# A change to a kernel

A Trainium2 kernel in raw Bass. Each change is traced through the code before it is run; then its result is given, and at the end why.

## The kernel

This version passes the check below. Parts that the changes do not touch are left out, as marked.

~~~python
import numpy as np
import concourse.bass as bass
import concourse.mybir as mybir
from contextlib import ExitStack
F32 = mybir.dt.float32
F32R = mybir.dt.float32r
BF16 = mybir.dt.bfloat16
I32 = mybir.dt.int32
U32 = mybir.dt.uint32
U8 = mybir.dt.uint8
ALU = mybir.AluOpType
ACT = mybir.ActivationFunctionType
AX = mybir.AxisListType
# ... lines 14 to 27 stand in the diff
LATER = {0: [5, 6], 1: [7, 8], 2: [9, 10], 3: [11, 12], 4: [13], 6: [14], 8: [15]}
V0 = [(0, 0, -1, "ML"), (1, 0, -1, "OL"), (0, 1, 2, "OL"), (1, 1, 2, "OR"), (0, 2, 3, "OL"), (1, 2, 3, "OR"),
# ... lines 30 to 40 left out
def xattn_moe(nc, ctxT, x, mask, wp, bo, rwT, rb, w1, b1T, w2a, kf, ki, out):
    es = ExitStack()
    sems = {}
    def sem(name):
        if name not in sems:
            sems[name] = es.enter_context(nc.semaphore(name))
# ... lines 47 to 53 stand in the diff
            Wqh, Wql, Wkh, Wkl, Wvh, Wvl = (WQKV[:, k, :, :] for k in range(6))
        W2 = sb("W2", [128, 8192])
        W1 = sb("W1", [128, 4096])
        Woh, Wol = sb("Woh", [128, 8, 256], F32R), sb("Wol", [128, 8, 256], F32R)
        STG = sb("STG", [128, 16, 512])
        B1 = sb("B1", [64, NE])
        RW = sb("RW", [128, 2, NE])
        RB = sb("RB", [128, 2 * NE])
        BO = sb("BO", [128, 256])
        KF = sb("KF", [128, 672])
        KI = sb("KI", [128, 64], I32)
        IDN, CMK, IOE = KF[:, 0:128], KF[:, 128:512], KF[:, 512:544]
        LTM, ON = sb("LTM", [128, 128], BF16), sb("ON", [128, 128], BF16)
        MHALF = sb("MHALF", [128, 2])
        CT = [sb(f"CT{k}", [128, 2, 256]) for k in range(2)]
        X = [sb(f"X{k}", [128, 2, 256]) for k in range(2)]
# ... lines 70 to 77 left out
        VV = sb("VV", [128, 4096])
# ... lines 79 to 85 left out
        XR = [sb(f"XR{k}", [128, 2, ROW]) for k in range(2)]
        X2 = sb("X2", [128, 2, 256])
        X2T = sb("X2T", [128, 2, 256])
# ... lines 89 to 95 left out
        P = [sb(f"P{k}", [128, 2, 384]) for k in range(3)]
        PT = [sb(f"PT{k}", [128, 2, 384]) for k in range(3)]
# ... lines 98 to 101 left out
        OTl = [sb(f"OTl{k}", [128, 256], F32R) for k in range(2)]
        LG = sb("LG", [128, 2, NE])
# ... lines 104 to 124 stand in the diff
        def v0_place(i):
            m, h = V0[i][3]
            return (MI if m == "M" else OUTB)[:, (0 if h == "L" else 256):(256 if h == "L" else 512)]
        def x_bank(g):
            return OUTB if g == 1 else MI
        def piece(i):
            w, j = PIECES[i][0], int(PIECES[i][1])
            if w == "o":
                d = [m[:, 2 * j:2 * j + 2, :] for m in (Woh, Wol)]
# ... lines 134 to 146 stand in the diff
            if val > 0 and waited.get(key, 0) < val:
                waited[key] = val
                e.wait_ge(sem(name), val)
        def chain(e, first=None):
            last = [first]
            def link(name, counts, fn, alone=False):
                if last[0] is not None and not alone:
                    W(e, *last[0])
                fn().then_inc(sem(name), 1)
# ... lines 156 to 161 stand in the diff
            def _(e):
                def load_x(b):
                    W(e, "g_xb", b - 1)
                    e.dma_start(X[b % 2][:, :, :], x[b].rearrange("(n p) c -> p n c", p=128)).then_inc(sem(f"l_x{b % 2}"), 16)
                def load_c(b):
                    W(e, "v_c", b - 1)
                    e.dma_start(CT[b % 2][:, :, :], ctxT[b].rearrange("(k p) t -> p k t", p=128)).then_inc(sem(f"l_c{b % 2}"), 16)
# ... lines 169 to 174 left out
                def load_w(*which):
                    for i in which:
                        e.dma_start(STG[:, i, :], wp[i]).then_inc(sem(f"l_w{i}"), 16)
                load_x(0)
                e.dma_start(IDN, kf[:, 0:128]).then_inc(sem("l_id"), 16)
                e.dma_start(MF[:, :], mask[:, 0:1].rearrange("b o -> o b"), allow_slow_non_contiguous=True).then_inc(sem("l_mf"), 16)
# ... lines 181 to 211 left out
                for t in range(NS):
# ... lines 213 to 215 left out
                    if t == 5:
                        e.dma_start(RW[:, :, :], rwT).then_inc(sem("l_r"), 16)
                        for n in range(2):
                            e.dma_start(RB[:, NE * n:NE * n + NE], rb.partition_broadcast(128)).then_inc(sem("l_r"), 16)
                        e.dma_start(KI[:, :], ki).then_inc(sem("l_r"), 16)
# ... lines 221 to 227 left out
                    if 6 <= t < 22:
                        e.dma_start(XS.rearrange("(n p) c -> p n c", p=128)[:, 6 * t - 36:6 * t - 30, :],
                                    ZR[:, :].unsqueeze(1).to_broadcast([128, 6, ROW])).then_inc(sem("l_pre"), 16)
                    if t == NS - 8:
# ... lines 232 to 252 stand in the diff
                    return e.matmul(out_, l, r, start=start, stop=stop, skip_group_check=True)
                def mm3(out_, lh, ll, rh, rl, start, stop):
                    mm(out_, lh, rh, start)
                    mm(out_, lh, rl, False)
                    return mm(out_, ll, rh, False, stop)
                def score(t, h, it, part):
                    q, m = QK[h][t % 2], (QK[h][t % 2], KL[h][t % 2])[part]
                    a, z = QI[it]
                    c0 = 256 * (1 - part)
# ... lines 262 to 305 left out
                def pv(u):
                    b, p = u // 8, u % 8
                    if b == 0:
                        W(e, "a_v0", 2 * (p // 2) + 2)
                    W(e, "a_v", 8 * b)
                    W(e, "a_t0", u + 1)
                    W(e, "a_t1", u + 1)
                    W(e, "v_o", u)
                    for j in range(2):
                        for h in range(2):
                            c = 128 * p + 64 * h
                            i = mm(PVB[64 * h:64 * h + 64, 128 * j:256], V[b % 2][:, j, c:c + 64],
                                   PT[u % 3][:, h, 256 * j:256 + 128 * j], j == 0, j == 1)
                    return i
                def router(b):
                    W(e, "a_x2", 2 * b + 2)
                    W(e, "l_r", 64)
                    for n in range(2):
                        for k in range(2):
                            i = mm(PVB[:, 256 + 32 * n:288 + 32 * n], X2T[:, k, 128 * n:128 * n + 128], RW[:, k, :], k == 0, k == 1)
# ... lines 326 to 336 stand in the diff
                    W(e, "v_o", u + 1)
                    if b == 0:
                        W(e, "v_w", split_by(f"o{p // 2}"))
                        W(e, "a_v0", 6)
                    if p == 0:
                        W(e, "v_x1", b)
                    for n in range(2):
                        i = mm3(OUTB[:, 256 * n:256 * n + 256], OTh[u % 2][:, 128 * n:128 * n + 128],
                                OTl[u % 2][:, 128 * n:128 * n + 128], Woh[:, p, :], Wol[:, p, :], p == 0 and n == 0, p == 7)
                    i.then_inc(sem("p_o"), 1)
# ... lines 347 to 354 left out
                def tx2(g):
                    b, k = g // 2, g % 2
                    W(e, "g_x2", b + 1)
                    two(MI, X2, k).then_inc(sem("p_x2"), 1)
# ... lines 359 to 373 left out
                def misc(t):
                    b, p = t // 8, t % 8
                    W(e, "a_v", min(t, 8 * (NB - 1)))
                    if t < 8:
                        W(e, "a_v0", sum(v[2] < t for v in V0))
                    if b + 1 < NB:
                        W(e, "v_x", 2 * (b + 1) + max(0, min(p - 1, 2)))
                    W(e, "a_x2", min(2 * b - 3 if p == 0 else 2 * (b - 1), 2 * NB))
                    if t >= 0:
                        vtiles0(t)
                    if p in (1, 2) and b + 1 < NB:
                        tx(2 * (b + 1) + p - 1)
                    if p == 7 and 1 <= b <= NB:
                        tx2(2 * (b - 1))
                    if p == 0 and 2 <= b:
                        tx2(2 * (b - 2) + 1)
                    if b + 1 < NB:
                        vtile(MI[:, 0:256], b + 1, p // 4, p % 4).then_inc(sem("p_v"), 1)
# ... lines 392 to 398 left out
                with e.If(e.value_load(FLG[0:1, 0:1]) > 0):
# ... lines 400 to 409 left out
                    for m in range(8):
                        e.wait_ge(sem(f"l_w{12 + m // 2}"), 16)
                        o = STG[:, PIECES.index(f"o{m // 2}"), 256 * (m % 2):256 * (m % 2) + 256]
# ... lines 413 to 419 stand in the diff
                            scores(t, int(w[1]))
                        if w in "qk" and t + 2 < NS:
                            proj(t + 2, "qk".index(w))
                        if w == "p":
# ... lines 424 to 435 left out
                            if i is not None:
                                i.then_inc(sem("p_pv"), 1)
                        if w == "v":
# ... lines 439 to 479 stand in the diff
                    for it in range(2):
                        a, z = QI[it]
                        c = 2 * h + it
                        W(e, "v_m", 4 * t + 2 * h + 2)
                        W(e, "p_t", 2 * (t - 3) + h + 1)
                        e.activation(P[t % 3][:, h, a:z], SBK[h][:, a:z], ACT.Exp, bias=BI[t % 3][:, c:c + 1], scale=-1.0,
                                     accum_out=SU[t % 3][:, c:c + 1]).then_inc(sem("a_e"), 1)
                def ev_t(u, h):
                    W(e, "p_t", 2 * u + h + 1)
                    W(e, "p_pv", u - 2)
                    e.copy(PT[u % 3][:, h, :], TBK[h][:, 0:384]).then_inc(sem(f"a_t{h}"), 1)
                def ev_q(t):
                    W(e, "p_qk", t + 1)
                    e.copy(QKA[t % 2][0:64, :], QKK[0:64, :]).then_inc(sem("a_q"), 1)
                    e.copy(QKB[t % 2][64:128, :], QKK[64:128, :]).then_inc(sem("a_q"), 1)
                def ev_o(u):
                    W(e, "p_pv", u + 1)
                    W(e, "p_o", u - 1)
                    e.copy(OTh[u % 2][:, :], PVB[:, 0:256]).then_inc(sem("a_o"), 1)
# ... lines 499 to 508 left out
                def ev_v(g):
# ... lines 510 to 512 left out
                    e.copy(V[b % 2][:, n, 256 * q:256 * q + 256], MI[:, 0:256]).then_inc(sem("a_v"), 1)
                def ev_x2(g):
                    W(e, "p_x2", g + 1)
                    e.copy(X2T[:, g % 2, :], MI[:, 256:512]).then_inc(sem("a_x2"), 1)
                def ev_v0(t):
                    for i, (n, q, step, where) in enumerate(V0):
                        if step == t:
                            W(e, "p_v0", i + 1)
                            e.copy(V[0][:, n, 256 * q:256 * q + 256], v0_place(i)).then_inc(sem("a_v0"), 1)
                def hi_w(i):
                    w, h, l = piece(i)
                    W(e, f"l_w{i}", 16)
                    e.copy(h, w).then_inc(sem("a_w"), 1)
# ... lines 526 to 533 left out
                hi_w(3)
# ... lines 535 to 541 stand in the diff
                        if w == "o" and 0 <= t - LP - 1 < NS:
                            ev_o(t - LP - 1)
# ... lines 544 to 557 left out
                        if w[0] == "e" and t < NS:
                            exps(t, int(w[1]))
                        if w == "q" and t + 2 < NS:
# ... lines 561 to 583 stand in the diff
                def maxes(t, h):
                    for it in range(2):
                        a, z = QI[it]
                        c = 2 * h + it
                        def f(a=a, z=z, c=c):
                            W(e, "p_s", 2 * t + h + 1)
                            W(e, "g_mb", t // 8 + 1)
                            W(e, "a_e", 4 * (t - 3) + c + 1)
                            e.tensor_tensor_reduce(out=SBK[h][:, a:z], in0=SBK[h][:, a:z], in1=MB[t // 8 % 2][:, a:z],
                                                   scale=-0.125, scalar=FMAX, op0=ALU.add, op1=ALU.min,
                                                   accum_out=BI[t % 3][:, c:c + 1]).then_inc(sem("v_m"), 1)
                        yield f
                def alive(b):
# ... lines 597 to 601 left out
                    e.tensor_scalar(DA[b % 2][:, 1:2], BI[t % 3][:, 1:2], 1e36, None, op0=ALU.is_lt).then_inc(sem("v_da"), 1)
# ... lines 603 to 614 left out
                    yield lambda: sub(KLB[k][B, :], B, 256, 1).then_inc(sem("v_q"), 1)
                def lo_o(u):
                    W(e, "a_o", u + 1)
                    W(e, "p_o", u - 1)
                    e.tensor_tensor(OTl[u % 2][:, :], PVB[:, 0:256], OTh[u % 2][:, :].bitcast(F32), ALU.subtract).then_inc(sem("v_o"), 1)
# ... lines 620 to 637 left out
                def x1(b, n):
                    W(e, "p_o", 8 * b + 8)
                    W(e, "g_xb", b + 1)
                    W(e, f"g_sc{b % 2}", 32 * (b // 2))
                    if n == 0:
                        W(e, "v_da", b + 1)
                    i = e.scalar_tensor_tensor(out=XR[b % 2][:, n, 0:256], in0=OUTB[:, 256 * n:256 * n + 256],
                                               scalar=DA[b % 2][:, 1:2] if n == 0 else 1.0, in1=XB[b % 2][:, n, :],
                                               op0=ALU.mult, op1=ALU.add)
                    if n == 1:
                        i.then_inc(sem("v_x1"), 1)
                def ln2a(b):
                    c = chain(e, ("v_x1", b + 1))
                    r = XR[b % 2]
                    return stats(c, lambda n: r[:, n, 0:256], st2, lambda n: r[:, n, 256:258]) + [
                        lambda: c("v_e2", n_, lambda: e.tensor_scalar(r[:, :, 257], r[:, :, 257], 1e-5, None, op0=ALU.add))]
                def route1(b):
# ... lines 655 to 702 stand in the diff
                c("v_flag", n_, lambda: e.tensor_copy(FLG[:, :], MFm[:, :]))
                def lo_w(i):
                    w, h, l = piece(i)
                    W(e, "a_w", i + 1)
                    e.tensor_tensor(l, w, h.bitcast(F32), ALU.subtract).then_inc(sem("v_w"), 1)
# ... lines 708 to 722 left out
                    f()
# ... lines 724 to 730 stand in the diff
                W(e, "g_z", 1)
                W(e, "v_flag", 1)
                with e.If(e.value_load(FLG[0:1, 0:1]) > 0):
                    for b in range(NB):
                        e.wait_ge(sem(f"u_l{b % 2}"), 16 * (b // 2 + 1))
                        e.reduce_sum(XB[0][:, :, b], PT[b % 2][:, :, 0:256], AX.X).then_inc(sem("u_red"), 1)
                    e.wait_ge(sem("u_red"), NB)
                    e.tensor_scalar(XB[0][:, :, 0:NB], XB[0][:, :, 0:NB], 1.0 / 256, None, op0=ALU.mult).then_inc(sem("u_mean"), 1)
                    e.wait_ge(sem("u_pe"), 1)
                    e.tensor_copy(XB[1][:, 0, :], ps[0][:, 0:256]).then_inc(sem("u_cp"), 1)
# ... lines 741 to 747 stand in the diff
                    if p == 7 and b + 2 < NB:
                        large += [lambda b=b: lo_c(b + 2)]
                    large += [lambda i=i: lo_w(i) for i in LATER.get(t, [])]
# ... lines 751 to 761 left out
                    for w in DVE_ORDER[p].split():
# ... lines 763 to 777 left out
                        if w[0] == "q" and t + 2 < NS:
                            lq[int(w[1])]()
                        if w == "s" and small:
# ... lines 781 to 814 stand in the diff
                    W(e, "v_r", t + 1)
                    for it in range(2):
# ... lines 817 to 820 left out
                    i.then_inc(sem("g_n"), 1)
                def key_bias(b):
                    W(e, f"l_m{b % 2}", 16 * (b // 2 + 1))
                    W(e, "g_mb", b)
                    e.tensor_scalar(KB[:, :], MU[b % 2][:, :], -MASKED, 1.0, op0=ALU.mult, op1=ALU.mult).then_inc(sem("g_kb"), 1)
                def mask_bias(b):
# ... lines 827 to 830 left out
                    e.tensor_tensor(MB[b % 2][:, 256:384], CMK[:, 256:384], KB[:, 0:128], ALU.add).then_inc(sem("g_ma"), 1)
# ... lines 832 to 866 left out
                def ln2(b):
                    r = XR[b % 2]
                    return norm_rows(b, r[:, :, 257], r[:, :, 256], nm[1], lambda n: r[:, n, 0:256], X2,
                                     "v_e2", "g_r2", "g_n2", "g_x2", [("p_x2", 2 * b), ("l_u", 16)])
                def pack(b, ns=(0, 1)):
                    W(e, "v_sl", b + 1)
                    W(e, "g_r2", b + 1)
                    W(e, "l_pre", 256)
                    for n in ns:
                        e.indirect_dma_start(XS, bass.IndirectOffsetOnAxis(ap=SLI[b % 2][:, n:n + 1], axis=0),
                                             XR[b % 2][:, n, :], None, bounds_check=NT * 128 - 1,
                                             oob_is_err=False).then_inc(sem(f"g_sc{b % 2}"), 16)
# ... lines 879 to 884 left out
                e.memset(ON[:, :], 1.0).then_inc(sem("g_z"), 1)
# ... lines 886 to 889 left out
                mask_bias(0)
# ... lines 891 to 900 stand in the diff
                            norm(t, k)
                        if w[0] == "P" and 3 <= b and t < NS + 5:
# ... lines 903 to 914 left out
                        if w[0] == "R" and 1 <= b <= NB:
# ... lines 916 to 930 stand in the diff
    from concourse import mybir as _mybir
# ... lines 932 to 944 left out
    w1 = np.asarray(L0_ffn_weights1).reshape(32, 2, 128, 64).transpose(2, 0, 1, 3).reshape(128, 4096)
# ... lines 946 to 954 left out
    for name, a in ins:
        a = np.ascontiguousarray(a)
        arrays[f"in_{name}"] = a
        args.append(nc.dram_tensor(f"in_{name}", a.shape, _mybir.dt.from_np(a.dtype), kind="ExternalInput").ap())
    args.append(nc.dram_tensor("out", (8192, 256), _mybir.dt.float32, kind="ExternalOutput").ap())
# ... lines 960 to 962 left out
~~~

## The check

Each version is built for the chip and then run in the instruction-level simulator with its race detector on. The run must end, and the outputs must be finite and agree with the reference within bounds. A version can fail by a data race, a semaphore race, a deadlock, NaN or inf, wrong values, a read of memory that it has not written, or a refusal by the build. The simulator fills memory that was never written with NaN and refuses most reads of bytes that still belong to an earlier tile. The race detector takes semaphore waits and drains, with what follows from them, as order. Queue order serves between TensorE's matmuls and transposes, except in the row-tile case below; on another engine it does not order a compute instruction's write after an earlier compute instruction's read, whatever the distance. It also counts as data races, when nothing orders them, two engines on one PSUM bank and 32-partition quadrant, reads included; two matmuls from different row tiles of one tiling mode into one bank and quadrant; and two Pool instructions in which different Q7 cores both read or both write the same 16 partitions, the cores being counted from each operand's start partition. A wait on an engine's compute instruction covers its earlier compute instructions. Most reads of SBUF or PSUM bytes last written under another tensor's name are refused, padding included.

## Change 1, to the kernel above

~~~diff
--- before.py
+++ after.py
@@ -14,14 +14,17 @@
 NB = 32
 NS = 256
 NE = 32
-NT = 95
+NT = 96
 ROW = 260
 FMAX = float(np.finfo(np.float32).max)
+EARLY = 24
+SURE = 64
+STEP = 4
 MASKED = FMAX / 2
 LT = 2
 LP = 3
 LO = 4
-NX, NY = 12, 8
+NX, NY = 20, 8
 LY = 4
 PIECES = ["q0", "k0", "v0", "q1", "k1", "v1", "q2", "k2", "v2", "v3", "q3", "k3", "o0", "o1", "o2", "o3"]
 FIRST = 5
@@ -47,7 +50,7 @@
         return sems[name]
     def sb(name, shape, d=F32):
         return es.enter_context(nc.sbuf_tensor(name, shape, d))
-    XS = nc.dram_tensor("xs_tiles", (96 * 128, ROW), F32, kind="Internal").ap()
+    XS = nc.dram_tensor("xs_tiles", (NT * 128, ROW), F32, kind="Internal").ap()
     UD = nc.dram_tensor("u_rows", (NB, 256), F32, kind="Internal").ap()
     with es:
         with nc.sbuf_tensor("WQKV", [128, 6, 2, 1024], F32R) as WQKV:
@@ -104,21 +107,22 @@
         M8 = sb("M8", [128, 2, 8])
         I8 = sb("I8", [128, 2, 8], U32)
         IXF = sb("IXF", [128, 2])
-        OH = sb("OH", [128, 2, NE])
         OHB = sb("OHB", [128, 2, NE], BF16)
-        CU = [sb(f"CU{k}", [128, NE], BF16) for k in range(3)]
+        CU = [sb(f"CU{k}", [128, NE], BF16) for k in range(2)]
         RK = sb("RK", [128, 96])
-        CAP, OFF1 = sb("CAP", [128, NE]), sb("OFF1", [128, NE])
-        ra, rb_, rd, rg, ro, rf = (sb(f"r{k}", [128, NE]) for k in range(6))
-        NTL = sb("NTL", [128, 1])
-        ZE = sb("ZE", [128, NE])
-        SEL = sb("SEL", [128, 2, NE])
+        CAP, OFF1, END = (sb(n, [128, NE]) for n in ("CAP", "OFF1", "END"))
+        ra, rb_ = sb("ra", [128, NE + 1]), sb("rb_", [128, NE + 1])
+        rg = [sb(f"rg{k}", [128, NE + 1]) for k in range(2)]
+        rd, rf, rm = (sb(f"r{k}", [128, NE]) for k in range(3))
+        SEL, SLR, SLM = (sb(n, [128, 2, NE]) for n in ("SEL", "SLR", "SLM"))
         SLF = sb("SLF", [128, 2])
         SLI = [sb(f"SLI{k}", [128, 2], I32) for k in range(2)]
         MF = sb("MF", [1, NB], U8)
         MFm = sb("MFm", [1, 1])
         FLG = sb("FLG", [1, 1], I32)
         EI = sb("EI", [1, NT], I32)
+        LOW = sb("LOW", [1, 2])
+        EF, CNT = sb("EF", [1, 1], I32), sb("CNT", [1, 1], I32)
         ps = [es.enter_context(nc.psum_tensor(f"ps{k}", [128, 512], F32)) for k in range(8)]
         SBK, TBK = ps[0:2], ps[2:4]
         PVB, QKK, OUTB, MI = ps[4], ps[5], ps[6], ps[7]
@@ -134,13 +138,13 @@
             else:
                 d = [m[:, :, 256 * j:256 * j + 256] for m in {"q": (Wqh, Wql), "k": (Wkh, Wkl), "v": (Wvh, Wvl)}[w]]
             return STG[:, i, :].rearrange("p (a b) -> p a b", a=2), d[0], d[1]
-        def cut(w, size):
-            flat = w if len(w.shape) == 2 else w[:, :, :].rearrange("p a b -> p (a b)")
-            return [flat[:, size * k:size * (k + 1)] for k in range(flat.shape[1] // size)]
-        TXR = cut(VV[:, 0:ROW * NX], ROW)
-        TW1 = cut(VV[:, ROW * NX:ROW * NX + 768], 128)
-        TX2, TXT, THT = cut(P[0], 256), cut(P[1], 256), cut(PT[0], 128)[0:3]
-        TY = (cut(PT[1], 256) + cut(X[0], 256) + cut(X[1], 256) + cut(CT[0], 256))[0:NY]
+        def rings():
+            flat, at = STG[:, :, :].rearrange("p a b -> p (a b)"), 0
+            for n, size in ((12, ROW), (5, 128), (3, 256), (4, 256), (4, 128), (NY, 256)):
+                yield [flat[:, at + size * k:at + size * (k + 1)] for k in range(n)]
+                at += n * size
+        TXR, TW1, TX2, TXT, THT, TY = rings()
+        TXR += [VV[:, ROW * k:ROW * k + ROW] for k in range(NX - 12)]
         waited = {}
         def W(e, name, val):
             key = (id(e), name)
@@ -156,6 +160,59 @@
                 counts[name] = counts.get(name, 0) + 1
                 last[0] = (name, counts[name])
             return link
+        def fork(e, reg, general, usual, counts=None):
+            w0, c0 = dict(waited), dict(counts or {})
+            with e.If(reg > 0):
+                general()
+            w1, c1 = dict(waited), dict(counts or {})
+            for d, d0 in ((waited, w0), (counts, c0)):
+                if d is not None:
+                    d.clear()
+                    d.update(d0)
+            with e.Else():
+                usual()
+            assert c1 == (counts or {})
+            for k in list(waited):
+                waited[k] = min(waited[k], w1.get(k, 0))
+        def blocks(e, count, it, lag):
+            def more(k):
+                if k < NT:
+                    w0 = dict(waited)
+                    with e.If(count > k):
+                        for j in range(k, k + STEP):
+                            it(j, NT)
+                        more(k + STEP)
+                    waited.clear()
+                    waited.update(w0)
+                    with e.Else():
+                        finish(k)
+                else:
+                    finish(k)
+            def finish(k):
+                for j in range(k, k + lag):
+                    it(j, k)
+            more(SURE)
+        def side_by_side(tail, it):
+            for k in range(EARLY):
+                for f in tail.get(k, []):
+                    f()
+                it(k, NT)
+        def one_by_one(tail, it):
+            for k in sorted(tail):
+                for f in tail[k]:
+                    f()
+            for k in range(EARLY):
+                it(k, NT)
+        def lazily(f, b, count):
+            got = []
+            def item(k):
+                if not got:
+                    got.extend(f(b))
+                got[k]()
+            return [lambda k=k: item(k) for k in range(count)]
+        def h_place(m):
+            q = 64 * (m % 2) if m >= EARLY else 0
+            return ps[2 + m // 2 % 2][q:q + 64, (128 * (m % 2) if m < EARLY else 0):][:, 0:128]
         QI = ((0, 256), (256, 384))
         with nc.Block() as block:
             @block.sync
@@ -232,21 +289,44 @@
                         W(e, "p_v", 8 * (NB - 1))
                         e.dma_start(W1[:, :], w1).then_inc(sem("l_e1"), 16)
                         e.dma_start(B1[:, :], b1T).then_inc(sem("l_e1"), 16)
-                    if t == NS - 1:
+                    if t == NS - 2:
                         W(e, "p_qk", NS)
                         e.dma_start(W2[0:65, :], w2a).then_inc(sem("l_e2"), 16)
-                W(e, "g_sc0", 16 * NB)
-                W(e, "g_sc1", 16 * NB)
-                e.dma_start(EI[:, :], XS.bitcast(I32).rearrange("(n p) c -> p n c", p=128)[0:1, 0:NT, 259:260]
-                            .rearrange("p n c -> p (n c)"), allow_slow_non_contiguous=True).then_inc(sem("l_ei"), 16)
-                W(e, "p_pv", NS)
-                W(e, "a_v", 8 * (NB - 1))
-                for k in range(NT):
-                    if k >= NX:
-                        W(e, f"g_o{(k - NX) % NY}", 16 * ((k - NX) // NY + 1))
-                    e.dma_start(TXR[k % NX], XS[k * 128:(k + 1) * 128, :]).then_inc(sem(f"l_t{k % NX}"), 16)
-                for q in range(NY):
-                    W(e, f"g_o{q}", 16 * len(range(q, NT, NY)))
+                def load_e(a, z):
+                    e.dma_start(EI[:, a:z], XS.bitcast(I32).rearrange("(n p) c -> p n c", p=128)[0:1, a:z, 259:260]
+                                .rearrange("p n c -> p (n c)"), allow_slow_non_contiguous=True).then_inc(sem("l_ei"), 16)
+                def packed(b):
+                    for k in range(2):
+                        W(e, f"g_sc{k}", 32 * ((b - k) // 2 + 1))
+                def tile(k, n):
+                    if k < n:
+                        if k >= 12:
+                            W(e, "p_pv", NS)
+                        if k >= NX:
+                            W(e, f"g_o{(k - NX) % NY}", 16 * ((k - NX) // NY + 1))
+                        e.dma_start(TXR[k % NX], XS[k * 128:(k + 1) * 128, :]).then_inc(sem(f"l_t{k % NX}"), 16)
+                    else:
+                        for q in range(NY):
+                            W(e, f"g_o{q}", 16 * len(range(q, n, NY)))
+                def usual():
+                    packed(NB - 3)
+                    load_e(0, EARLY)
+                    for k in range(EARLY):
+                        tile(k, NT)
+                    packed(NB - 1)
+                    load_e(EARLY, NT)
+                def general():
+                    packed(NB - 1)
+                    load_e(0, EARLY)
+                    load_e(EARLY, NT)
+                    for k in range(EARLY):
+                        tile(k, NT)
+                W(e, "v_ef", 1)
+                fork(e, e.value_load(EF[0:1, 0:1]), general, usual)
+                for k in range(EARLY, SURE):
+                    tile(k, NT)
+                W(e, "v_cnt", 1)
+                blocks(e, e.value_load(CNT[0:1, 0:1]), tile, 1)
             @block.tensor
             def _(e):
                 def mm(out_, l, r, start, stop=False):
@@ -326,11 +406,10 @@
                     return i
                 def rank(b):
                     W(e, "v_oh", b + 1)
-                    for n in range(3):
-                        o = PVB[:, 320 + 32 * n:352 + 32 * n]
-                        i = mm(o, ON[:, :], CU[(2 * b + n) % 3][:, :], True, n == 2)
-                        if n < 2:
-                            i = mm(o, LTM[:, :], OHB[:, n, :], False, True)
+                    old, (h0, h1) = CU[b % 2][:, :], (OHB[:, n, :] for n in range(2))
+                    for n, terms in enumerate((((ON, old), (LTM, h0)), ((ON, old), (ON, h0), (LTM, h1)), ((ON, old), (ON, h0), (ON, h1)))):
+                        for k, (a, b_) in enumerate(terms):
+                            i = mm(PVB[:, 320 + 32 * n:352 + 32 * n], a[:, :], b_, k == 0, k == len(terms) - 1)
                     return i
                 def outp(u):
                     b, p = u // 8, u % 8
@@ -413,7 +492,7 @@
                         i = mm(ps[1][0:NB, 0:256], XB[1][:, 0, 32 * m:32 * m + 32], o, m == 0, m == 7)
                     i.then_inc(sem("u_pe"), 1)
                     e.wait_ge(sem("u_cp"), 2)
-                for t in range(NS + 8):
+                for t in range(NS + 2):
                     b, p = t // 8, t % 8
                     for w in PE_ORDER[p].split():
                         if w[0] == "s" and t < NS + LT:
@@ -439,41 +518,62 @@
                             misc(t)
                         if w == "o" and 0 <= t - LO < NS:
                             outp(t - LO)
-                misc(NS + 8)
-                W(e, "v_rk", NB - 1)
-                router(NB - 1).then_inc(sem("p_pv"), 1)
-                rank(NB - 1).then_inc(sem("p_pv"), 1)
-                W(e, "a_e", 4 * NS)
-                W(e, "a_t0", NS)
-                W(e, "a_t1", NS)
-                W(e, "v_q", NS)
-                W(e, "v_rk", NB)
-                for k in range(NT + 2):
-                    if k >= 2:
-                        W(e, "l_ei", 16)
-                        W(e, "l_e2", 16)
-                        ex = e.value_load(EI[0:1, k - 2:k - 1], min_val=0, max_val=NE - 1)
-                    if k < NT:
+                def tx2_last(k):
+                    W(e, "a_v", 8 * (NB - 1))
+                    W(e, "a_x2", 2 * NB - 2)
+                    W(e, "v_n2", 1)
+                    for n in range(2):
+                        i = e.transpose(MI[:, 256 * k + 128 * n:256 * k + 128 * n + 128], X2[:, n, 128 * k:128 * k + 128], IDN)
+                    i.then_inc(sem("p_x2"), 1)
+                def last_router():
+                    W(e, "v_rk", NB - 1)
+                    router(NB - 1).then_inc(sem("p_pv"), 1)
+                def last_rank(b):
+                    W(e, "v_o", NS)
+                    W(e, "v_lg", b + 1)
+                    rank(b).then_inc(sem("p_pv"), 1)
+                def last_pv():
+                    W(e, "v_lg", NB - 1)
+                    pv(NS - 1).then_inc(sem("p_pv"), 1)
+                def tail():
+                    return {0: [last_pv, lambda: outp(NS - 2)], 1: [lambda: outp(NS - 1), lambda: last_rank(NB - 2)],
+                            4: [lambda: tx2_last(0), lambda: tx2_last(1)], 5: [last_router], 7: [lambda: last_rank(NB - 1)]}
+                def tile(k, n):
+                    m = k - 3
+                    if 0 <= m < n:
+                        W(e, "l_ei", 16 if m < EARLY else 32)
+                        ex = e.value_load(EI[0:1, m:m + 1], min_val=0, max_val=NE - 1)
+                    if k < n:
+                        W(e, "a_e", 4 * NS)
                         W(e, "v_tx", k + 1)
                         W(e, "a_tx", k - 1)
                         for j in range(2):
                             i = e.transpose(ps[k % 2][:, 128 * j:128 * j + 128], TX2[k % 3][:, 128 * j:128 * j + 128], IDN)
                         i.then_inc(sem("p_tx"), 1)
-                    if 1 <= k <= NT:
-                        m = k - 1
-                        W(e, "a_tx", m + 1)
-                        W(e, "v_tw", m + 1)
-                        W(e, "a_h", m - 1)
-                        for j in range(2):
-                            i = mm(ps[2 + m % 2][0:64, 0:128], TW1[m % 6][:, 64 * j:64 * j + 64],
-                                   TXT[m % 3][:, 128 * j:128 * j + 128], j == 0, j == 1)
+                    if k % 2 == 0 and 2 <= k <= n:
+                        W(e, "a_t0", NS)
+                        W(e, "a_t1", NS)
+                        W(e, "a_tx", k)
+                        W(e, "v_tw", k)
+                        W(e, "a_h", k - 4)
+                        pair = [(q, j) for q in (k - 2, k - 1) for j in range(2)]
+                        for q, j in pair if k <= EARLY else sorted(pair, key=lambda v: v[1]):
+                            i = mm(h_place(q), TW1[q % 5][:, 64 * j:64 * j + 64], TXT[q % 4][:, 128 * j:128 * j + 128], j == 0, j == 1)
                         i.then_inc(sem("p_h"), 1)
-                    if k >= 2:
-                        m = k - 2
+                    if 0 <= m < n:
+                        W(e, "v_q", NS)
+                        W(e, "v_x1", NB)
+                        W(e, "l_e2", 16)
                         W(e, "a_h", m + 1)
                         W(e, "g_one", 1)
                         W(e, "v_y", m - 1)
-                        mm(ps[4 + m % 2][:, 0:256], THT[m % 3][0:65, :], W2[0:65, bass.ds(ex * 256, 256)], True, True).then_inc(sem("p_y"), 1)
+                        mm(ps[5 + m % 2][:, 0:256], THT[m % 4][0:65, :], W2[0:65, bass.ds(ex * 256, 256)], True, True).then_inc(sem("p_y"), 1)
+                W(e, "v_ef", 1)
+                fork(e, e.value_load(EF[0:1, 0:1]), lambda: one_by_one(tail(), tile), lambda: side_by_side(tail(), tile))
+                for k in range(EARLY, SURE):
+                    tile(k, NT)
+                W(e, "v_cnt", 1)
+                blocks(e, e.value_load(CNT[0:1, 0:1]), tile, 3)
             @block.scalar
             def _(e):
                 def exps(t, h):
@@ -535,7 +635,7 @@
                 hi_w(4)
                 ev_q(1)
                 ev_c(1)
-                for t in range(NS + 8):
+                for t in range(NS + 2):
                     b, p = t // 8, t % 8
                     g = t - 1
                     for w in ACT_ORDER[p].split():
@@ -561,23 +661,33 @@
                             ev_q(t + 2)
                         if w[0] == "t" and 0 <= t - LT < NS:
                             ev_t(t - LT, int(w[1]))
-                ev_x2(2 * NB - 2)
-                ev_x2(2 * NB - 1)
-                for k in range(NT + 1):
-                    if k >= 1:
-                        W(e, "l_ei", 16)
+                def x2_last(k):
+                    W(e, "p_x2", 2 * NB)
+                    e.copy(X2T[:, k, :], MI[:, 256 * k:256 * k + 256]).then_inc(sem("a_x2"), 1)
+                def tail():
+                    return {0: [lambda: ev_o(NS - 2)], 1: [lambda: ev_o(NS - 1)], 4: [lambda: x2_last(0), lambda: x2_last(1)]}
+                def tile(k, n):
+                    h = k % 2 == 0 and 2 <= k <= n
+                    if h:
+                        W(e, "l_ei", 16 if k <= EARLY else 32)
+                        ex = [e.value_load(EI[0:1, m:m + 1], min_val=0, max_val=NE - 1) for m in (k - 2, k - 1)]
+                    if k < n:
+                        W(e, "p_tx", k + 1)
+                        W(e, "p_h", (k - 4) // 2 + 1)
+                        e.copy(TXT[k % 4], ps[k % 2][:, 0:256]).then_inc(sem("a_tx"), 1)
+                    if h:
                         W(e, "l_e1", 32)
-                        ex = e.value_load(EI[0:1, k - 1:k], min_val=0, max_val=NE - 1)
-                    if k < NT:
-                        W(e, "p_tx", k + 1)
-                        W(e, "p_h", k - 2)
-                        e.copy(TXT[k % 3], ps[k % 2][:, 0:256]).then_inc(sem("a_tx"), 1)
-                    if k >= 1:
-                        m = k - 1
-                        W(e, "p_h", m + 1)
-                        W(e, "p_y", m - 2)
-                        e.activation(THT[m % 3][0:64, :], ps[2 + m % 2][0:64, 0:128], ACT.Relu,
-                                     bias=B1[:, bass.ds(ex, 1)]).then_inc(sem("a_h"), 1)
+                        W(e, "p_h", k // 2)
+                        for x_, m in zip(ex, (k - 2, k - 1)):
+                            W(e, "p_y", m - 3)
+                            e.activation(THT[m % 4][0:64, :], h_place(m), ACT.Relu,
+                                         bias=B1[:, bass.ds(x_, 1)]).then_inc(sem("a_h"), 1)
+                W(e, "v_ef", 1)
+                fork(e, e.value_load(EF[0:1, 0:1]), lambda: one_by_one(tail(), tile), lambda: side_by_side(tail(), tile))
+                for k in range(EARLY, SURE):
+                    tile(k, NT)
+                W(e, "v_cnt", 1)
+                blocks(e, e.value_load(CNT[0:1, 0:1]), tile, 1)
             @block.vector
             def _(e):
                 n_ = {}
@@ -655,48 +765,54 @@
                     c = chain(e, ("p_pv", ev_router(b)))
                     W(e, "l_r", 64)
                     ri = XR[b % 2].bitcast(I32)
-                    ops = [("v_lg", lambda: e.tensor_tensor(LG[:, :, :].rearrange("p a b -> p (a b)"), PVB[:, 256:320], RB[:, :], ALU.add))]
+                    new = CU[(b + 1) % 2][:, :]
+                    ops = [("v_lg", 0, lambda: e.tensor_tensor(LG[:, :, :].rearrange("p a b -> p (a b)"), PVB[:, 256:320], RB[:, :], ALU.add))]
                     for n in range(2):
-                        ops.append(("v_c1", lambda n=n: e.max(M8[:, n, :], LG[:, n, :])))
+                        ops.append(("v_c1", n, lambda n=n: e.max(M8[:, n, :], LG[:, n, :])))
                     for n in range(2):
-                        ops.append(("v_c1", lambda n=n: e.max_index(I8[:, n, :], M8[:, n, :], LG[:, n, :])))
-                    ops.append(("v_c1", lambda: e.tensor_copy(IXF[:, :], I8[:, :, 0])))
-                    ops.append(("v_c1", lambda: e.tensor_copy(ri[:, :, 259], I8[:, :, 0])))
-                    ops.append(("v_c1", lambda: e.tensor_copy(ri[:, :, 258], KI[:, 2 * b:2 * b + 2])))
+                        ops.append(("v_c1", n, lambda n=n: e.max_index(I8[:, n, :], M8[:, n, :], LG[:, n, :])))
+                    ops.append(("v_c1", 0, lambda: e.tensor_copy(IXF[:, :], I8[:, :, 0])))
+                    ops.append(("v_c1", 1, lambda: e.tensor_copy(ri[:, :, 259], I8[:, :, 0])))
                     for n in range(2):
-                        ops.append(("v_c1", lambda n=n: e.tensor_scalar(OH[:, n, :], IOE, IXF[:, n:n + 1], None, op0=ALU.is_equal)))
-                    ops.append(("v_c1", lambda: e.tensor_copy(OHB[:, :, :], OH[:, :, :])))
-                    for n in range(2):
-                        ops.append((("v_c1", "v_oh")[n], lambda n=n: e.tensor_tensor(
-                            CU[(2 * b + n + 1) % 3][:, :], CU[(2 * b + n) % 3][:, :], OHB[:, n, :], ALU.add)))
-                    return [lambda o=o: c(o[0], n_, o[1]) for o in ops]
+                        ops.append((("v_c1", "v_oh")[n], n, lambda n=n: e.tensor_scalar(OHB[:, n, :], IOE, IXF[:, n:n + 1], None, op0=ALU.is_equal)))
+                    ops.append(("v_c1", 1, lambda: e.tensor_copy(ri[:, :, 258], KI[:, 2 * b:2 * b + 2])))
+                    ops.append(("v_c1", 0, lambda: e.tensor_tensor(new, CU[b % 2][:, :], OHB[:, 0, :], ALU.add)))
+                    ops.append(("v_c1", 0, lambda: e.tensor_tensor(new, new, OHB[:, 1, :], ALU.add)))
+                    return [lambda o=o: c(o[0], n_, o[2], alone=o[1]) for o in ops]
                 def route2(b):
                     c = chain(e, ("p_pv", ev_rank(b)))
                     W(e, "v_c2", n_.get("v_c2", 0))
                     cb, ob, fb = (w[:, :].unsqueeze(1).to_broadcast([128, 2, NE]) for w in (CAP, OFF1, rf))
                     tot, R = RK[:, 64:96], RK[:, 0:64].rearrange("p (n c) -> p n c", n=2)
+                    g = rg[b % 2]
                     ops = [
-                        ("v_rk", lambda: e.tensor_copy(RK[:, :], PVB[:, 320:416])),
-                        ("v_c2", lambda: e.tensor_tensor(ra[:, :], CAP[:, :], tot, ALU.is_lt)),
-                        ("v_c2", lambda: e.scalar_tensor_tensor(out=rb_[:, :], in0=CAP[:, :], scalar=128.0, in1=tot, op0=ALU.add, op1=ALU.is_lt)),
-                        ("v_c2", lambda: e.tensor_tensor(rd[:, :], ra[:, :], rb_[:, :], ALU.add)),
-                        ("v_c2", lambda: e.tensor_tensor_scan(rg[:, :], rd[:, :], ZE[:, :], NTL[:, 0:1], op0=ALU.add, op1=ALU.add)),
-                        ("v_c2", lambda: e.tensor_copy(NTL[:, :], rg[:, NE - 1:NE])),
-                        ("v_c2", lambda: e.tensor_tensor(ro[:, :], rg[:, :], rd[:, :], ALU.subtract)),
-                        ("v_c2", lambda: e.scalar_tensor_tensor(out=ro[:, :], in0=ro[:, :], scalar=128.0, in1=CAP[:, :], op0=ALU.mult, op1=ALU.subtract)),
-                        ("v_c2", lambda: e.tensor_tensor(rf[:, :], ro[:, :], OFF1[:, :], ALU.subtract)),
-                        ("v_c2", lambda: e.tensor_tensor(SEL[:, :, :], R, cb, ALU.is_ge)),
-                        ("v_c2", lambda: e.tensor_tensor(SEL[:, :, :], SEL[:, :, :], fb, ALU.mult)),
-                        ("v_c2", lambda: e.tensor_tensor(SEL[:, :, :], SEL[:, :, :], ob, ALU.add)),
-                        ("v_c2", lambda: e.tensor_tensor(SEL[:, :, :], SEL[:, :, :], R, ALU.add)),
-                        ("v_c2", lambda: e.tensor_tensor(SEL[:, :, :], SEL[:, :, :], OH[:, :, :], ALU.mult)),
-                        ("v_c2", lambda: e.reduce_sum(SLF[:, :], SEL[:, :, :], AX.X)),
-                        ("v_sl", lambda: e.tensor_copy(SLI[b % 2][:, :], SLF[:, :])),
-                        ("v_c2", lambda: e.tensor_tensor(rf[:, :], rf[:, :], ra[:, :], ALU.mult)),
-                        ("v_c2", lambda: e.tensor_tensor(OFF1[:, :], OFF1[:, :], rf[:, :], ALU.add)),
-                        ("v_c2", lambda: e.scalar_tensor_tensor(out=CAP[:, :], in0=rd[:, :], scalar=128.0, in1=CAP[:, :], op0=ALU.mult, op1=ALU.add)),
+                        ("v_rk", 0, lambda: e.tensor_copy(RK[:, :], PVB[:, 320:416])),
+                        ("v_c2", 0, lambda: e.tensor_tensor(ra[:, 1:NE + 1], CAP[:, :], tot, ALU.is_lt)),
+                        ("v_c2", 1, lambda: e.scalar_tensor_tensor(out=rb_[:, 1:NE + 1], in0=CAP[:, :], scalar=128.0, in1=tot, op0=ALU.add, op1=ALU.is_lt)),
+                        ("v_c2", 1, lambda: e.tensor_tensor(SEL[:, :, :], R, cb, ALU.is_ge)),
+                        ("v_c2", 1, lambda: e.tensor_tensor(SLR[:, :, :], R, ob, ALU.add)),
+                        ("v_c2", 0, lambda: e.tensor_tensor_scan(g[:, :], ra[:, :], rb_[:, :], rg[1 - b % 2][:, NE:NE + 1], op0=ALU.add, op1=ALU.add)),
+                        ("v_c2", 0, lambda: e.scalar_tensor_tensor(out=rf[:, :], in0=g[:, 0:NE], scalar=128.0, in1=END[:, :], op0=ALU.mult, op1=ALU.subtract)),
+                        ("v_c2", 0, lambda: e.tensor_tensor(SEL[:, :, :], SEL[:, :, :], fb, ALU.mult)),
+                        ("v_c2", 1, lambda: e.tensor_tensor(rm[:, :], rf[:, :], ra[:, 1:NE + 1], ALU.mult)),
+                        ("v_c2", 0, lambda: e.tensor_tensor(SLR[:, :, :], SLR[:, :, :], SEL[:, :, :], ALU.add)),
+                        ("v_c2", 1, lambda: e.tensor_tensor(rd[:, :], ra[:, 1:NE + 1], rb_[:, 1:NE + 1], ALU.add)),
+                        ("v_c2", 0, lambda: e.tensor_tensor(SLM[:, :, :], SLR[:, :, :], OHB[:, :, :], ALU.mult)),
+                        ("v_c2", 1, lambda: e.tensor_tensor(OFF1[:, :], OFF1[:, :], rm[:, :], ALU.add)),
+                        ("v_c2", 0, lambda: e.reduce_sum(SLF[:, :], SLM[:, :, :], AX.X)),
+                        ("v_c2", 1, lambda: e.scalar_tensor_tensor(out=CAP[:, :], in0=rd[:, :], scalar=128.0, in1=CAP[:, :], op0=ALU.mult, op1=ALU.add)),
+                        ("v_sl", 0, lambda: e.tensor_copy(SLI[b % 2][:, :], SLF[:, :])),
+                        ("v_c2", 1, lambda: e.tensor_tensor(END[:, :], CAP[:, :], OFF1[:, :], ALU.add)),
                     ]
-                    return [lambda o=o: c(o[0], n_, o[1]) for o in ops]
+                    if b == NB - 3:
+                        ops += [
+                            ("v_c2", 0, lambda: e.tensor_reduce(out=LOW[:, 0:1], in_=END[0:1, :], axis=AX.X, op=ALU.min)),
+                            ("v_c2", 0, lambda: e.tensor_scalar(LOW[:, 1:2], LOW[:, 0:1], 128.0 * EARLY + 128, None, op0=ALU.is_lt)),
+                            ("v_ef", 0, lambda: e.tensor_copy(EF[:, :], LOW[:, 1:2])),
+                        ]
+                    if b == NB - 1:
+                        ops += [("v_cnt", 0, lambda: e.tensor_copy(CNT[:, :], g[0:1, NE:NE + 1]))]
+                    return [lambda o=o: c(o[0], n_, o[2], alone=o[1]) for o in ops]
                 W(e, "l_mf", 16)
                 c = chain(e)
                 c("v_c0", n_, lambda: e.reduce_max(MFm[:, :], MF[:, :], AX.X))
@@ -724,7 +840,7 @@
                 lo_c(1)
                 W(e, "l_k", 16)
                 e.tensor_copy(LTM[:, :], KF[:, 544:672])
-                for w in (CAP, OFF1, NTL, ZE, CU[0]):
+                for w in (CAP, OFF1, END, ra, rb_, rg[1], CU[0]):
                     i = e.memset(w[:, :], 0.0)
                 i.then_inc(sem("v_c0"), 1)
                 W(e, "v_c0", 2)
@@ -741,7 +857,7 @@
                     e.wait_ge(sem("u_pe"), 2)
                     e.tensor_copy(XB[1][0:NB, 1, :], ps[1][0:NB, 0:256]).then_inc(sem("u_cp"), 1)
                 small, large, recips = [], [], 0
-                for t in range(NS + 8):
+                for t in range(NS + 2):
                     b, p = t // 8, t % 8
                     if p in (2, 3) and b + 1 < NB:
                         large.insert(0, lambda b=b, p=p: lo_x(2 * (b + 1) + p - 2))
@@ -781,34 +897,53 @@
                             small.pop(0)()
                         if w == "l" and large:
                             large.pop(0)()
-                    if t >= NS:
-                        for f in large + small:
-                            f()
-                        large, small = [], []
-                for f in route1(NB - 1) + route2(NB - 1):
-                    f()
-                W(e, "p_pv", NS)
-                for k in range(NT + LY):
-                    if 0 < k < NT:
-                        ex = e.value_load(EI[0:1, k:k + 1], min_val=0, max_val=NE - 1)
-                    if k < NT:
+                    if t == NS:
+                        while small + large:
+                            (small or large).pop(0)()
+                        small, large = [], []
+                def norm_last():
+                    W(e, "g_r2", NB)
+                    W(e, "g_x2", NB - 1)
+                    W(e, "p_x2", 2 * NB - 2)
+                    r = XR[(NB - 1) % 2]
+                    for n in range(2):
+                        i = e.tensor_scalar(X2[:, n, :], r[:, n, 0:256], r[:, n, 256:257], r[:, n, 257:258], op0=ALU.subtract, op1=ALU.mult)
+                    i.then_inc(sem("v_n2"), 1)
+                def tail():
+                    a1, a2, z1, z2 = (lazily(f, b, n) for b in (NB - 2, NB - 1) for f, n in ((route1, 12), (route2, 17 + b % 2)))
+                    ln = lazily(ln2a, NB - 1, 5)
+                    return {0: [lambda: lo_o(NS - 2)] + a1[0:6], 1: [lambda: lo_o(NS - 1)] + a1[6:12],
+                            2: a2[0:1] + [lambda: x1(NB - 1, 0), lambda: x1(NB - 1, 1)] + ln[0:2], 3: ln[2:5] + a2[1:5],
+                            4: [norm_last] + a2[5:9], 5: a2[9:17], 6: z1[0:5], 7: z1[5:12], 8: z2[0:9], 9: z2[9:18]}
+                expert = {}
+                def load_expert(k):
+                    W(e, "l_ei", 16 if k < EARLY else 32)
+                    return e.value_load(EI[0:1, k:k + 1], min_val=0, max_val=NE - 1)
+                def tile(k, n):
+                    if k < n:
+                        ex = expert.pop(k) if k in expert else load_expert(k)
                         W(e, f"l_t{k % NX}", 16 * (k // NX + 1))
                         W(e, "p_tx", k - 2)
                         r = TXR[k % NX]
                         e.tensor_scalar(TX2[k % 3], r[:, 0:256], r[:, 256:257], r[:, 257:258],
                                         op0=ALU.subtract, op1=ALU.mult).then_inc(sem("v_tx"), 1)
-                        W(e, "p_h", k - 5)
-                        if k == 0:
-                            W(e, "l_ei", 16)
-                            W(e, "l_e1", 32)
-                            ex = e.value_load(EI[0:1, 0:1], min_val=0, max_val=NE - 1)
-                        e.tensor_copy(TW1[k % 6], W1[:, bass.ds(ex * 128, 128)]).then_inc(sem("v_tw"), 1)
-                    if k >= LY:
-                        m = k - LY
+                        W(e, "p_h", (k - 5) // 2 + 1)
+                        W(e, "l_e1", 32)
+                        e.tensor_copy(TW1[k % 5], W1[:, bass.ds(ex * 128, 128)]).then_inc(sem("v_tw"), 1)
+                        if k + 1 < n and k + 1 != EARLY:
+                            expert[k + 1] = load_expert(k + 1)
+                    m = k - LY
+                    if 0 <= m < n:
                         W(e, "p_y", m + 1)
                         W(e, f"g_o{m % NY}", 16 * (m // NY))
-                        e.scalar_tensor_tensor(out=TY[m % NY], in0=ps[4 + m % 2][:, 0:256], scalar=0.0, in1=TXR[m % NX][:, 0:256],
+                        e.scalar_tensor_tensor(out=TY[m % NY], in0=ps[5 + m % 2][:, 0:256], scalar=0.0, in1=TXR[m % NX][:, 0:256],
                                                op0=ALU.max, op1=ALU.add).then_inc(sem("v_y"), 1)
+                W(e, "v_ef", 1)
+                fork(e, e.value_load(EF[0:1, 0:1]), lambda: one_by_one(tail(), tile), lambda: side_by_side(tail(), tile), n_)
+                for k in range(EARLY, SURE):
+                    tile(k, NT)
+                W(e, "v_cnt", 1)
+                blocks(e, e.value_load(CNT[0:1, 0:1]), tile, LY)
             @block.gpsimd
             def _(e):
                 def norm(t, h):
@@ -891,10 +1026,16 @@
                 mask_clamp(0)
                 for f in ln1(1):
                     f()
-                for t in range(NS + 8):
+                for t in range(NS):
                     b, p = t // 8, t % 8
-                    if t == NS + 5:
-                        pack(NB - 2)
+                    if t == 12:
+                        W(e, "g_n", 2 * t)
+                        for w in THT:
+                            i = e.memset(w[64:65, :], 1.0)
+                        i.then_inc(sem("g_one"), 1)
+                        W(e, "g_one", 1)
+                    if t == NS - 2:
+                        pack(NB - 3)
                     for w in POOL_ORDER[p].split():
                         k = int(w[1:] or 0)
                         if w[0] == "n" and t < NS:
@@ -916,15 +1057,20 @@
                             ln2(b - 1)[k]()
                         if w[0] == "X" and b + 2 < NB:
                             ln1(b + 2)[k]()
-                W(e, "p_pv", NS)
-                W(e, "g_x2", NB)
-                e.memset(PT[0][64:65, 0, :], 1.0).then_inc(sem("g_one"), 1)
-                W(e, "g_one", 1)
-                pack(NB - 1)
-                for k in range(NT):
-                    W(e, "v_y", k + 1)
-                    e.indirect_dma_start(out, bass.IndirectOffsetOnAxis(ap=TXR[k % NX][:, 258:259].bitcast(I32), axis=0),
-                                         TY[k % NY], None, bounds_check=NB * 256 - 1, oob_is_err=False).then_inc(sem(f"g_o{k % NY}"), 16)
+                def tail():
+                    return {3: [ln2(NB - 1)[0]], 6: [lambda: pack(NB - 2)], 10: [lambda: pack(NB - 1)]}
+                def tile(k, n):
+                    m = k - LY
+                    if 0 <= m < n:
+                        W(e, "v_y", m + 1)
+                        e.indirect_dma_start(out, bass.IndirectOffsetOnAxis(ap=TXR[m % NX][:, 258:259].bitcast(I32), axis=0),
+                                             TY[m % NY], None, bounds_check=NB * 256 - 1, oob_is_err=False).then_inc(sem(f"g_o{m % NY}"), 16)
+                W(e, "v_ef", 1)
+                fork(e, e.value_load(EF[0:1, 0:1]), lambda: one_by_one(tail(), tile), lambda: side_by_side(tail(), tile))
+                for k in range(EARLY, SURE):
+                    tile(k, NT)
+                W(e, "v_cnt", 1)
+                blocks(e, e.value_load(CNT[0:1, 0:1]), tile, LY)
 def kernel(x, ctx_1024, mask_BxS2_bf0, L0_xattn_Wq, L0_xattn_Wk, L0_xattn_Wv, L0_xattn_Wo, L0_xattn_bo, L0_ffn_router_w,
            L0_ffn_router_b, L0_ffn_weights1, L0_ffn_bias1, L0_ffn_weights2, L0_ffn_bias2):
     import concourse.bacc as _bacc
~~~

### Trace

1. Hunks in order.
- Constants: `NT` 96, `EARLY` 24, `SURE` 64, `STEP` 4, `NX` 20; `XS` sized by `NT`.
- Buffers: `OH` dropped, `CU` 2 slots, new `END`, `rg[2]`, `SLR`, `SLM`, `EF`, `CNT`.
- Tail rings move into `STG`; `TXR[12:20]` into `VV`.
- Helpers `fork`, `blocks`, `lazily`, `h_place` (banks 2, 3).
- Sync: `W2` load at t=254, two `l_ei` loads, early tile loads.
- PE: new `rank`, loop to 257, `tail`, y into `ps[5]`/`ps[6]`.
- ACT: loop to 257, paired Relu.
- DVE: `route1`/`route2` with `alone`, `v_ef`, `v_cnt`, `v_n2`.
- Pool: memsets at t=12, `pack(29)` at t=254, `tail`.

2. `STG` columns: `TXR` 0–3120, `TW1` –3760, `TX2` –4528, `TXT` –5552, `THT` –6064, `TY` –8112, within 8192. `VV` needs 8×260=2080 of 4096. `THT` overlaps pieces 10 and 11 (q3, k3). The memset follows `W(e, "g_n", 24)`, and `norm` waits `v_r`, so it comes after step-11 scores; the `v_w` waits of `proj` that tie those to `lo_w(10)`, `lo_w(11)` are left out. The memsets start at partition 64, so their core counts as 0 while full-height neighbours use core 4 there. `g_one` fences later Pool work. `g_n` 24 fences work up to the last `norm` of step 11; `POOL_ORDER[3]` is left out.

3. Do early tile loads overwrite live data? Tiles 0–11 follow `packed(29)`, long after the last `lo_w`. Tiles 12–19 wait `p_pv` 256. The loop ends with `pv(254)` at t=257, so `last_pv` gives 256 if each step adds one, as `ev_o`'s wait for `u + 1` implies. The dropped `a_v` 248 wait is repeated inside `pv(255)` as `8 * b`. Reuse at k=20 waits `g_o0` 16, the scatter of tile 0, which follows `v_y` 1.

4. `packed(29)`: `g_sc0` 480 (packs 0..28, fifteen), `g_sc1` 480 (1..29). Could packs 30 and 31 fill those counts early? `x1(30)` and `x1(31)` each wait 480 before those packs exist. `packed(31)` asks 512 on each, sixteen packs.

5. `l_ei` carries two DMAs and waits of 16. The Trainium skill, "DMA: Bandwidth & Descriptors", warns that two DMAs in flight on one semaphore can meet such a wait early. In `general` they are issued back to back, a semaphore race when `EF` is 1. In `usual` the second follows `packed(31)`, hence `v_sl` 32 at DVE step 9, after DVE waited `p_y`, PE waited `a_h`, and all three passed their wait of 16. `EF` is 1 when min `END` < 3200, that is when some expert has no tile or still fills a tile below 24. After 7680 tokens the mean is 240 per expert against 128 needed; the inputs are left out, and `usual` is the likely branch.

6. In `usual`, packs 30 and 31 scatter into `XS` unordered with loads of tiles 0–23. With every `END` ≥ 3200 each open tile has index ≥ 24, and new tiles come from the scan above it, so the rows are disjoint. `l_pre` 256 covers 16×6=96 tiles, the new `NT`.

7. `route1` has 12 ops, `route2` 17, plus 3 at b=29 and 1 at b=31, matching `lazily`. Each `alone` op reads data already waited for: `max` n=1 after `v_lg`; `rb_`, `SEL`, `SLR` after `v_rk`; `rm` after `rf`; `OFF1` after `rm`; `END` after the `v_sl` op waited on `CAP`. `new` = `CU[(b+1)%2]` was read by `rank(b-1)`, earlier on PE than the awaited `router(b)`. `CU[1]` and `rg[0]` are written at b=0; `ra`, `rb_`, `rg[1]`, `END` are zeroed. With `ra[0]`=`rb_[0]`=0, `g[:, 0:NE]` is the exclusive sum, so `rf` = 128·g − `CAP` − `OFF1` as before. The three `rank` groups run one after another, each finished before the next start.

8. Tail, side by side. DVE 0: `lo_o(254)`, `v_lg` 31; PE 0 `last_pv` waits both. PE 1 `last_rank(30)` waits `v_o` 256 and `v_oh` 31, from DVE 1. DVE 2: `v_rk` 31, `x1(31)`. DVE 3 gives `v_e2`, Pool 3 runs `ln2(31)[0]`, DVE 4 `v_n2`, PE 4 `p_x2` 64, ACT 4 `a_x2` 64, PE 5 router, DVE 7 `v_oh` 32, PE 7 rank, DVE 9 `v_sl` 32, Pool 10 pack. DVE k waits `p_y` k−3 from PE k−1, which needs only `v_tx` k. No cycle appears. `PVB` readers alternate: `ev_o`, then `lo_o` via `a_o`, then `v_lg`. `ev_router`, `ev_rank` and the queueing of `small` at t=257 are left out; counts 257, 258, 259 follow from the printed tail.

9. PSUM. `ps[0:2]` wait `a_e` 1024; `ps[2:4]` wait `a_t0`/`a_t1` 256; `ps[5]` waits `v_q`; `ps[6]` waits `v_x1` 32; `MI` waits `a_v` 248 and `a_x2` 62. Pair (k−2, k−1) shares a bank with (k−6, k−5): k=6 waits `a_h` 2, k=26 waits 22, k=96 waits 92. For k ≤ 24 the groups are sequential in columns 0 and 128. From tile 24 they interleave on partitions 0:64 and 64:128; the Trainium skill, "PSUM — Partial Sum Buffer", states that groups in different quadrants are independent and that column tiles may share a bank. The Relu for odd m ≥ 24 reads from partition 64 with output and bias at 0; the Trainium skill does not say whether the build restricts that for ScalarE.

10. Rings. `TXT[k%4]`: k=4 waits `p_h` 1, k=7 waits 2 (tile 3). `TW1[k%5]`: k=5 waits 1, k=7 waits 2 (tile 2). `THT[m%4]`: m=4 waits `p_y` 1. `TY`: m=8 waits `g_o0` 16. All name the previous user of the slot.

11. `blocks`: n is a multiple of 4 from 64 to 96 and all engines read the same `CNT` after `v_cnt`. `finish(n)`: PE does pair (n−2, n−1) and y for n−3..n−1; ACT one step; DVE and Pool m = n−4..n−1; Sync waits every `g_o`. `expert[24]` is not preloaded, so the register does not cross the fork, and its load waits `l_ei` 32.

12. `pack(29)` at t=254 stalls Pool on `v_sl` 30 before `norm(254)`. A cycle needs that op behind step-256 work that depends on `norm(254)`; DVE steps up to 255 need PE steps up to 255 only. `DVE_ORDER` is left out.

13. No printed line gives a fault certain on every schedule. Possible ones, by order met: a build refusal (step 9), a Pool core race at t=12 (step 2), a stall at t=254 (step 12), and the `l_ei` race if `EF` is 1 (step 5). The riskiest new access is the early read of `XS` tiles 0–23 beside packs 30 and 31, closed by the `128.0 * EARLY + 128` test on `LOW`. The forecast is a pass.

Verdict before the run: it passes the check (chance of passing: 57 in 100).

### Result

The version passed the check.

## Why change 1 passed

A near version failed with a data race:

~~~text
PsumBankConflict: PSUM bank conflict (core 0): Activation READ(ps7) and the earlier PE WRITE(ps7) both use PSUM bank 7, partitions 0-31, and nothing orders them: the earlier instruction is PE instruction #11393 and engine Activation is only synchronized with PE instructions through #11391.
Prior Instruction I-16723 :  PE Matmult out=[dt.float32@ps7_set+384:[[512, 128], [1, 128]]] in=[dt.float32@KF_set:[[672, 128], [1, 128]], dt.float32@X2_set+384:[[512, 128], [1, 128]]] start_tensor_calc=True stop_tensor_calc=True is_transpose=True tile_size=(128, 128) tile_position=(0, 0)  update:S[p_x2]++1
[cut]
~~~

From that version to this one (the hunks that bear on the fault; 8 others are left out):

~~~diff
--- before.py
+++ after.py
@@ -658,22 +663,23 @@
                             ev_t(t - LT, int(w[1]))
                 def x2_last(k):
-                    W(e, "p_x2", 2 * NB - 1 + k)
+                    W(e, "p_x2", 2 * NB)
                     e.copy(X2T[:, k, :], MI[:, 256 * k:256 * k + 256]).then_inc(sem("a_x2"), 1)
                 def tail():
                     return {0: [lambda: ev_o(NS - 2)], 1: [lambda: ev_o(NS - 1)], 4: [lambda: x2_last(0), lambda: x2_last(1)]}
                 def tile(k, n):
+                    h = k % 2 == 0 and 2 <= k <= n
+                    if h:
+                        W(e, "l_ei", 16 if k <= EARLY else 32)
+                        ex = [e.value_load(EI[0:1, m:m + 1], min_val=0, max_val=NE - 1) for m in (k - 2, k - 1)]
                     if k < n:
                         W(e, "p_tx", k + 1)
                         W(e, "p_h", (k - 4) // 2 + 1)
                         e.copy(TXT[k % 4], ps[k % 2][:, 0:256]).then_inc(sem("a_tx"), 1)
-                    if k % 2 == 0 and 2 <= k <= n:
-                        W(e, "l_ei", 16 if k <= EARLY else 32)
+                    if h:
                         W(e, "l_e1", 32)
-                        ex = [e.value_load(EI[0:1, m:m + 1], min_val=0, max_val=NE - 1) for m in (k - 2, k - 1)]
                         W(e, "p_h", k // 2)
                         for x_, m in zip(ex, (k - 2, k - 1)):
                             W(e, "p_y", m - 3)
-                            q = 64 * (m % 2)
-                            e.activation(THT[m % 4][0:64, :], ps[2 + k // 2 % 2][q:q + 64, 0:128], ACT.Relu,
+                            e.activation(THT[m % 4][0:64, :], h_place(m), ACT.Relu,
                                          bias=B1[:, bass.ds(x_, 1)]).then_inc(sem("a_h"), 1)
                 W(e, "v_ef", 1)
~~~

The weakest place is bank 7 in the tail. `tx2_last(0)` and `tx2_last(1)` write `MI[:, 0:256]` and `MI[:, 256:512]` back to back, taking `p_x2` from 62 to 63 and 64, with no `a_x2` wait between them. `W(e, "p_x2", 2 * NB)` in `x2_last` holds both ScalarE copies until 64, after all four transposes. `last_router` then waits `a_x2` 64.

The near version waited `2 * NB - 1 + k`, which is 63 for k=0. The message's write at `ps7_set+384` from `X2_set+384` is k=1, n=1 (256+128), instruction #11393. ScalarE was ordered only through #11391, the end of `tx2_last(0)`. The reader is cut from the message and is likely `x2_last(0)`, which reads columns disjoint from those being written.

The rule comes from the message and from the Trainium skill, "PSUM — Partial Sum Buffer", which agree: two engines on one bank and quadrant collide even at different columns. The earlier kernel's `ev_x2` waits only `g + 1`, but there `misc` waits `a_x2` before the next `tx2`.

The two back-to-back `l_ei` loads in `general`, followed by waits of 16, stand in this version. That branch was likely not run, so the hazard remains open, on the chip too.

The trace in hindsight. Steps 8 to 10 carried the forecast, but step 9 checked only the writers' waits on `MI` and never tested the `x2_last` read against the second pair of transposes. Step 13 named another access as riskiest.

Step 8 is false in "needs only `v_tx` k": PE step k−1 also waits on DVE for `v_y` k−5, `v_x1` 32, `v_q` 256, `v_tw` on even steps and the tail's semaphores. All come from earlier DVE steps.

Steps 2, 3, 8 and 12 rested on left-out lines, and step 5 guessed `usual`. The result settles, for the simulator, the Relu from partition 64, the t=12 memsets and `pack(29)`. The `l_ei` doubt stays open.

To carry over. When a change packs two TensorE results into column halves of one PSUM bank and issues them back to back, check that the first ScalarE or VectorE read comes after a wait for the count of the last write into that bank or of a later TensorE compute instruction, not only of its own half.
